# A change to a kernel

A Trainium2 kernel in Tile for eight cores. Each change is traced through the code before it is run; then its result is given, and at the end why.

## The inputs

From the reference program:

~~~python
kernel_name = 'mk_adj_resnorm_d4_adj_r2_63b20f'
~~~

The reference program's inputs, by name, type and shape, before any split over the cores:

~~~text
x: bfloat16 [64, 128, 128]
adj: bfloat16 [64, 128, 128]
L0_gnn_W: bfloat16 [128, 256]
L0_gnn_b: bfloat16 [128]
L1_gnn_W: bfloat16 [128, 128]
L1_gnn_a: bfloat16 [256]
L2_gnn_weight: bfloat16 [128, 128]
L2_gnn_bias: bfloat16 [128]
L3_gnn_W1: bfloat16 [256, 128]
L3_gnn_b1: bfloat16 [128]
L3_gnn_W2: bfloat16 [128, 128]
L3_gnn_b2: bfloat16 [128]
L3_gnn_gamma: bfloat16 [128]
L3_gnn_beta: bfloat16 [128]
~~~

## The kernel

This version passes the check below.

~~~python
from concourse import mybir, bass
from concourse.masks import make_identity
BF = mybir.dt.bfloat16
F32 = mybir.dt.float32
AF = mybir.ActivationFunctionType
ALU = mybir.AluOpType
X = mybir.AxisListType.X
NB = 8
PCH = frozenset(c for c in range(2, 64) if (c % 2 == 0 and c not in (16, 18)) or c % 16 == 13)
FB = 7
NA = 6
EPS = 1e-5
def input_shard_spec():
    s = ("core_a", "core_b", "hbm")
    return {"x": (s, None, None), "adj": (s, None, None)}
def kernel(tc, ins, outs):
    nc = tc.nc
    V, S, G, T = nc.vector, nc.scalar, nc.gpsimd, nc.tensor
    out = outs[0]
    from contextlib import ExitStack
    with ExitStack() as es:
        cp = es.enter_context(tc.tile_pool(name="const", bufs=1))
        wp = es.enter_context(tc.tile_pool(name="work", bufs=2))
        kp = es.enter_context(tc.tile_pool(name="keep", bufs=4))
        bp = es.enter_context(tc.tile_pool(name="mf", bufs=17))
        mp = es.enter_context(tc.tile_pool(name="mt", bufs=4))
        dp = es.enter_context(tc.tile_pool(name="dram", bufs=5, space=bass.MemoryType.DRAM))
        sp = es.enter_context(tc.tile_pool(name="sq", bufs=6))
        yp = es.enter_context(tc.tile_pool(name="yps", bufs=3, space=bass.MemoryType.PSUM))
        ap = es.enter_context(tc.tile_pool(name="aps", bufs=1, space=bass.MemoryType.PSUM))
        pp = es.enter_context(tc.tile_pool(name="pps", bufs=1, space=bass.MemoryType.PSUM))
        E = mybir.EngineType
        es.enter_context(tc.manual_schedule(engines={E.PE, E.Activation, E.DVE, E.Pool}))
        st_ = {"startup": True}
        def psum(shape, dt=F32):
            if st_["startup"]:
                return yp.tile(shape, dt, name="pre", tag="y")
            return pp.tile(shape, dt, name="pre", tag="pre")
        S.preload_act_table_set("natural_log_exp_and_others")
        xs = cp.tile([128, NB, 128], BF, name="xs")
        adj = cp.tile([128, NB, 128], BF, name="adj")
        w0 = cp.tile([128, 256], BF, name="w0")
        b0r = cp.tile([1, 128], BF, name="b0r")
        w1 = cp.tile([128, 129], BF, name="w1")
        a_bc = cp.tile([128, 256], BF, name="a_bc")
        w2 = cp.tile([128, 128], BF, name="w2")
        b2l_bc = cp.tile([128, 128], BF, name="b2l_bc")
        w31 = cp.tile([128, 2, 128], BF, name="w31")
        w32 = cp.tile([128, 128], BF, name="w32")
        b31r = cp.tile([1, 128], BF, name="b31r")
        rows = cp.tile([128, 3, 128], BF, name="rows")
        cols = cp.tile([128, 2], BF, name="cols")
        D = nc.sync.dma_start
        def bc(ap, n):
            return ap.unsqueeze(0).broadcast_to([128, n])
        S.dma_start(out=w0[:], in_=ins["L0_gnn_W"][:, :])
        xT = cp.tile([128, NB, 128], BF, name="xT")
        aT = cp.tile([128, NB, 128], BF, name="aT")
        def loadT(dst, src, lo, hi):
            nc.sync.dma_start_transpose(out=dst[:, lo:hi, :].rearrange("p b n -> p (b n)"), in_=src[lo:hi].rearrange("b n d -> (b n) d"))
        loadT(xT, ins["x"], 0, 2)
        S.dma_start(out=adj[:, 0:2, :], in_=ins["adj"][0:2].rearrange("b n d -> n b d"))
        S.dma_start(out=xs[:, 0:2, :], in_=ins["x"][0:2].rearrange("b n d -> n b d"))
        loadT(aT, ins["adj"], 0, 2)
        D(out=b0r[:], in_=ins["L0_gnn_b"][:].unsqueeze(0))
        D(out=w1[:, 0:128], in_=ins["L1_gnn_W"][:, :])
        D(out=a_bc[:], in_=bc(ins["L1_gnn_a"][:], 256))
        D(out=w2[:], in_=ins["L2_gnn_weight"][:, :])
        D(out=b2l_bc[:], in_=bc(ins["L2_gnn_bias"][:], 128))
        D(out=xs[:, 2:NB, :], in_=ins["x"][2:NB].rearrange("b n d -> n b d"))
        D(out=adj[:, 2:NB, :], in_=ins["adj"][2:NB].rearrange("b n d -> n b d"))
        loadT(xT, ins["x"], 2, NB)
        loadT(aT, ins["adj"], 2, NB)
        D(out=w31[:], in_=ins["L3_gnn_W1"][:, :].rearrange("(t h) k -> h t k", t=2))
        D(out=b31r[:], in_=ins["L3_gnn_b1"][:].unsqueeze(0))
        D(out=w32[:], in_=ins["L3_gnn_W2"][:, :])
        for k, nme in enumerate(["L3_gnn_b2", "L3_gnn_gamma", "L3_gnn_beta"]):
            D(out=rows[:, k, :], in_=bc(ins[nme][:], 128))
        with nc.allow_non_contiguous_dma(reason="bias columns"):
            D(out=cols[:, 0:1], in_=ins["L3_gnn_b1"][:].unsqueeze(1))
            D(out=cols[:, 1:2], in_=ins["L3_gnn_b2"][:].unsqueeze(1))
        ident = cp.tile([128, 128], BF, name="ident")
        make_identity(nc, ident[:])
        ones1 = cp.tile([1, 128], BF, name="ones1")
        V.memset(ones1[:], 1.0)
        onesd = cp.tile([128, 128], BF, name="onesd")
        V.memset(onesd[:], 1.0 / 128)
        sel = cp.tile([128, 128], BF, name="sel")
        V.memset(sel[:], 0.0)
        V.memset(sel[:, 63:64], 1.0 / 128)
        epsc = cp.tile([128, 1], F32, name="epsc")
        V.memset(epsc[:], EPS)
        wab = cp.tile([128, 256], BF, name="wab")
        warep = cp.tile([128, 2, 128], BF, name="warep")
        w2c = cp.tile([128, 128], BF, name="w2c")
        w2g = cp.tile([128, 128], BF, name="w2g")
        b2cg = cp.tile([128, 128], BF, name="b2cg")
        b2col = cp.tile([128, 1], F32, name="b2col")
        b2bf = cp.tile([128, 1], BF, name="b2bf")
        b2sq = cp.tile([128, 120], BF, name="b2sq")
        V.memset(b2sq[:], 0.0)
        w2cT = cp.tile([128, 128], BF, name="w2cT")
        wM = cp.tile([128, 128], BF, name="wM")
        v2 = cp.tile([128, 1], F32, name="v2")
        deg = cp.tile([128, NB], F32, name="deg")
        rdeg = cp.tile([128, NB], F32, name="rdeg")
        dis = cp.tile([128, NB], F32, name="dis")
        def setup_l0():
            p = psum([128, 2, 128], BF)
            T.transpose(p[:, 0, :], w0[:, 0:128], ident[:])
            T.transpose(p[:, 1, :], w0[:, 128:256], ident[:])
            S.copy(wab[:], p[:].rearrange("p a b -> p (a b)"))
        def setup_l1():
            tmpa = cp.tile([128, 2, 128], F32, name="tmpa")
            V.tensor_tensor(tmpa[:], w1[:, 0:128].unsqueeze(1).broadcast_to([128, 2, 128]),
                            a_bc[:].rearrange("p (t o) -> p t o", t=2), ALU.mult)
            wa = cp.tile([128, 2], F32, name="wa")
            V.reduce_sum(wa[:], tmpa[:], axis=X)
            V.tensor_copy(w1[:, 128:129], wa[:, 1:2])
            V.tensor_copy(warep[:], wa[:].unsqueeze(2).broadcast_to([128, 2, 128]))
        def setup_l3():
            mean2 = cp.tile([128, 2], F32, name="mean2")
            V.reduce_sum(mean2[:, 0:1], w32[:], axis=X)
            V.reduce_sum(mean2[:, 1:2], rows[:, 0, :], axis=X)
            V.tensor_scalar(mean2[:], mean2[:], 1.0 / 128, None, ALU.mult)
            V.tensor_scalar(w2c[:], w32[:], mean2[:, 0:1], None, ALU.subtract)
            V.scalar_tensor_tensor(w2g[:], w32[:], mean2[:, 0:1], rows[:, 1, :], ALU.subtract, ALU.mult)
            V.scalar_tensor_tensor(b2cg[:], rows[:, 0, :], mean2[:, 1:2], rows[:, 1, :], ALU.subtract, ALU.mult)
            V.tensor_scalar(b2col[:], cols[:, 1:2], mean2[:, 1:2], None, ALU.subtract)
            V.tensor_copy(b2bf[:], b2col[:])
            V.tensor_tensor(b2sq[:, 56:64], b2col[:].broadcast_to([128, 8]), b2col[:].broadcast_to([128, 8]), ALU.mult)
        def setup_gram():
            p = psum([128, 128], BF)
            T.transpose(p[:], w2c[:], ident[:])
            S.copy(w2cT[:], p[:])
            p = psum([128, 129])
            T.matmul(p[:, 0:128], w2cT[:], w2cT[:], start=True, stop=True)
            T.matmul(p[:, 128:129], w2cT[:], b2bf[:], start=True, stop=True)
            S.copy(wM[:], p[:, 0:128])
            S.mul(v2[:], p[:, 128:129], 2.0)
        def setup_deg(sl):
            n = sl.stop - sl.start
            V.reduce_sum(deg[:, sl], adj[:, sl, :], axis=X)
            V.reciprocal(rdeg[:, sl], deg[:, sl])
        def setup_dis():
            d1 = cp.tile([128, NB], F32, name="d1")
            V.tensor_scalar(d1[:], deg[:], 1.0, None, ALU.add)
            z1 = cp.tile([128, NB], F32, name="z1")
            V.tensor_scalar(z1[:], d1[:], 0.0, None, ALU.is_equal)
            V.tensor_tensor(d1[:], d1[:], z1[:], ALU.add)
            S.activation(d1[:], d1[:], AF.Ln)
            S.activation(d1[:], d1[:], AF.Exp, scale=-0.5)
            V.tensor_scalar(z1[:], z1[:], -1.0, 1.0, ALU.mult, ALU.add)
            V.tensor_tensor(dis[:], d1[:], z1[:], ALU.mult)
        def ln_stats(r):
            st = wp.tile([128, 6], F32, name="st")
            V.bn_stats(st[:], r)
            mv = wp.tile([128, 2], F32, name="mv")
            V.bn_aggr(mv[:], st[:])
            return mv
        def ln_rstd(mv):
            rs = wp.tile([128, 1], F32, name="rs")
            S.activation(rs[:], mv[:, 1:2], AF.Ln, bias=epsc[:, 0:1])
            S.activation(rs[:], rs[:], AF.Exp, scale=-0.5)
            return rs
        def ln_apply(outap, r, mv, rs):
            V.tensor_scalar(outap, r, mv[:, 0:1], rs[:, 0:1], ALU.subtract, ALU.mult)
        def pair_ln_stats(r, mv, nb):
            st = [wp.tile([128, 6], F32, name=f"st{j}") for j in range(nb)]
            for j in range(nb):
                V.bn_stats(st[j][:], r[:, j, :])
            for j in range(nb):
                V.bn_aggr(mv[:, j, :], st[j][:])
        def pair_rstd(mv, nb):
            rs = wp.tile([128, nb], F32, name="rs2", tag=f"rs2_{nb}")
            S.activation(rs[:], mv[:, :, 1], AF.Ln, bias=epsc[:, 0:1])
            S.activation(rs[:], rs[:], AF.Exp, scale=-0.5)
            return rs
        def pair_apply(o, r, mv, rs, nb):
            for j in range(nb):
                V.tensor_scalar(o[:, j, :], r[:, j, :], mv[:, j, 0:1], rs[:, j:j + 1], ALU.subtract, ALU.mult)
        def prelude(b0, nb):
            bs = range(b0, b0 + nb)
            x = xs[:, b0:b0 + nb, :]
            def transposed(a, name):
                aT = wt([128, nb, 128], name, tag="xT")
                if b0 >= 4:
                    nc.sync.dma_start_transpose(out=aT[:], in_=a[:].rearrange("p b d -> p (b d)"))
                    yield "P5"
                    return aT
                yield "P"
                p = psum([128, nb, 128], BF)
                for j in range(nb):
                    T.transpose(p[:, j, :], a[:, j, :], ident[:])
                yield "E"
                S.copy(aT[:], p[:])
                yield "P"
                return aT
            def wt(shape, name, dt=BF, tag=None):
                return wp.tile(shape, dt, name=name, tag=f"{tag or name}_{nb}")
            def kt(shape, name, dt=BF):
                return kp.tile(shape, dt, name=name, tag=f"{name}_{nb}", bufs=3 if nb == 2 else 2)
            p = psum([128, nb, 256])
            for j in range(nb):
                T.matmul(p[:, j, :], xT[:, b0 + j, :], wab[:], start=True, stop=False)
                T.matmul(p[:, j, 0:128], ones1[:], b0r[:], start=False, stop=True)
            yield "E"
            pu = wt([128, nb, 256], "pu")
            V.tensor_copy(pu[:, :, 128:256], p[:, :, 128:256])
            S.copy(pu[:, :, 0:128], p[:, :, 0:128])
            yield "P"
            p = psum([128, nb, 128])
            for j, b in enumerate(bs):
                T.matmul(p[:, j, :], adj[:, b, :], pu[:, j, 128:256], start=True, stop=True)
            yield "E"
            t = wt([128, nb, 128], "t")
            for j, b in enumerate(bs):
                V.scalar_tensor_tensor(t[:, j, :], p[:, j, :], rdeg[:, b:b + 1], pu[:, j, 0:128], ALU.mult, ALU.add)
            r = wt([128, nb, 128], "r")
            V.scalar_tensor_tensor(r[:], t[:], 0.0, x, ALU.max, ALU.add)
            mv = wt([128, nb, 2], "mv2", F32)
            pair_ln_stats(r, mv, nb)
            yield "E"
            rs = pair_rstd(mv, nb)
            yield "E2"
            x1 = wt([128, nb, 128], "x1")
            pair_apply(x1, r, mv, rs, nb)
            x1T = yield from transposed(x1, "x1T")
            p = psum([128, nb, 129])
            for j in range(nb):
                T.matmul(p[:, j, :], x1T[:, j, :], w1[:], start=True, stop=True)
            yield "E"
            sj = wt([128, nb], "sj", F32)
            V.tensor_copy(sj[:], p[:, :, 128])
            hx = wt([128, nb, 129], "hx")
            V.memset(hx[:, :, 128:129], 1.0)
            S.copy(hx[:, :, 0:128], p[:, :, 0:128])
            yield "P"
            p = psum([128, nb, 2, 128])
            for j in range(nb):
                T.matmul(p[:, j, 1, :], warep[:, 1, :], x1T[:, j, :], start=True, stop=True)
                T.matmul(p[:, j, 0, :], warep[:, 0, :], x1T[:, j, :], start=True, stop=True)
            yield "EH"
            sm = wt([128, nb], "sm", F32)
            V.reduce_max(sm[:], p[:, :, 1, :], axis=X)
            s8 = wt([128, 2, nb], "s8", F32)
            V.tensor_scalar(s8[:, 0, :], sm[:], 0.8, None, ALU.mult)
            V.tensor_scalar(s8[:, 1, :], sm[:], -0.8, None, ALU.mult)
            pq = wt([128, 2, nb], "pq", F32)
            V.tensor_tensor(pq[:, 0, :], sj[:], sm[:], ALU.subtract)
            V.tensor_scalar(pq[:, 1, :], pq[:, 0, :], 0.2, None, ALU.mult)
            yield "E"
            AB = wt([128, nb, 2, 128], "AB")
            S.activation(pq[:], pq[:], AF.Exp)
            for j in range(nb):
                S.activation(AB[:, j, 0, :], p[:, j, 0, :], AF.Exp, scale=0.8, bias=s8[:, 0, j:j + 1])
                S.activation(AB[:, j, 1, :], p[:, j, 0, :], AF.Exp, scale=-0.8, bias=s8[:, 1, j:j + 1])
            yield "P"
            p = psum([128, nb, 128])
            for j in range(nb):
                T.matmul(p[:, j, :], aT[:, b0 + j, :], hx[:, j, 0:128], start=True, stop=True)
            yield "E"
            for j in range(nb):
                for h in range(2):
                    V.tensor_scalar(AB[:, j, h, :], AB[:, j, h, :], 1.0, pq[:, h, j:j + 1], ALU.min, ALU.mult)
            ET = wt([128, nb, 128], "ET")
            V.tensor_tensor(ET[:], AB[:, :, 0, :], AB[:, :, 1, :], ALU.max)
            aw = wt([128, nb, 128], "aw")
            (S.copy if nb == 1 else V.tensor_copy)(aw[:], p[:])
            yield "P"
            p = psum([128, nb, 129])
            for j in range(nb):
                T.matmul(p[:, j, :], ET[:, j, :], hx[:, j, :], start=True, stop=True)
            yield "E"
            rd = wt([128, nb], "rd", F32)
            V.reciprocal(rd[:], p[:, :, 128])
            o = wt([128, nb, 128], "o", tag="t")
            for j in range(nb):
                V.scalar_tensor_tensor(o[:, j, :], p[:, j, 0:128], rd[:, j:j + 1], aw[:, j, :], ALU.mult, ALU.add)
            r1 = wt([128, nb, 128], "r1")
            V.scalar_tensor_tensor(r1[:], o[:], 0.2, o[:], ALU.mult, ALU.max)
            r = wt([128, nb, 128], "r")
            V.tensor_tensor(r[:], r1[:], x1[:], ALU.add)
            mv = wt([128, nb, 2], "mv2", F32)
            pair_ln_stats(r, mv, nb)
            yield "E"
            rs = pair_rstd(mv, nb)
            yield "E2"
            x2 = wt([128, nb, 128], "x2")
            pair_apply(x2, r, mv, rs, nb)
            x2T = yield from transposed(x2, "x2T")
            p = psum([128, nb, 128])
            for j in range(nb):
                T.matmul(p[:, j, :], x2T[:, j, :], w2[:], start=True, stop=True)
            yield "E"
            xb = wt([128, nb, 128], "xb")
            V.tensor_tensor(xb[:], x2[:], b2l_bc[:].unsqueeze(1).broadcast_to([128, nb, 128]), ALU.add)
            s = wt([128, nb, 128], "s", tag="ET")
            for j, b in enumerate(bs):
                S.activation(s[:, j, :], p[:, j, :], AF.Copy, scale=dis[:, b:b + 1])
            yield "P"
            p = psum([128, nb, 128])
            for j in range(nb):
                T.matmul(p[:, j, :], aT[:, b0 + j, :], s[:, j, :], start=True, stop=False)
                T.matmul(p[:, j, :], ident[:], s[:, j, :], start=False, stop=True)
            yield "E"
            r = wt([128, nb, 128], "r")
            for j, b in enumerate(bs):
                V.scalar_tensor_tensor(r[:, j, :], p[:, j, :], dis[:, b:b + 1], xb[:, j, :], ALU.mult, ALU.add)
            mv = wt([128, nb, 2], "mv2", F32)
            pair_ln_stats(r, mv, nb)
            yield "E"
            rs = pair_rstd(mv, nb)
            yield "E2"
            x3 = kt([128, nb, 128], "x3")
            pair_apply(x3, r, mv, rs, nb)
            x3T = yield from transposed(x3, "x3T")
            p = psum([128, 2, nb, 128])
            T.matmul(p[:, 0, :, :], w31[:, 0, :], x3T[:], start=True, stop=True)
            T.matmul(p[:, 1, :, :], w31[:, 1, :], x3T[:], start=True, stop=True)
            yield "E"
            hjT = kt([128, nb, 128], "hjT")
            V.tensor_copy(hjT[:], p[:, 1, :, :])
            up = kt([128, nb, 128, 2], "up")
            S.activation(up[:], p[:, 0, :, :].unsqueeze(3).broadcast_to([128, nb, 128, 2]), AF.Identity, bias=cols[:, 0:1])
            for j, b in enumerate(bs):
                st_[b] = dict(x3=x3[:, j, :], aT=aT[:, b0 + j, :], up=up[:, j, :, :], hjT=hjT[:, j, :])
            if FB in bs:
                yield "P"
                ph = psum([128, 2, 128])
                T.matmul(ph[:], x3T[:, FB - b0, :], w31[:], start=True, stop=False)
                T.matmul(ph[:, 0, :], ones1[:], b31r[:], start=False, stop=True)
                yield "E"
                uh = cp.tile([128, 2, 128], BF, name="uh")
                S.copy(uh[:], ph[:])
                ud = dp.tile([128, 128], BF, name="ud")
                D(out=ud[:], in_=uh[:, 0, :])
                nhj = cp.tile([128, 128], BF, name="nhj")
                G.tensor_scalar(nhj[:], uh[:, 1, :], -1.0, None, ALU.mult)
                st_[FB].update(ud=ud, hj=uh[:, 1, :], nhj=nhj)
        mfs = {}
        def mf_load(f):
            q = f % 8
            mf = bp.tile([128, 16, 128], BF, name="mfF", bufs=3) if q < 3 else bp.tile([128, 16, 128], BF, name="mf")
            D(out=mf[:], in_=st_[FB]["ud"][q * 16:(q + 1) * 16, :].unsqueeze(0).broadcast_to([128, 16, 128]))
            mfs[f] = mf
        def f_chunk(f):
            V.tensor_tensor(mfs[f][:], mfs[f][:], st_[FB]["nhj"][:].unsqueeze(1).broadcast_to([128, 16, 128]), ALU.max)
        mts, sqs = {}, {}
        def is_p(c):
            return c in PCH
        def p_chunk(c):
            d = st_[c // 8]
            q = c % 8
            mT = mp.tile([128, 16, 128], BF, name="mTp", bufs=5)
            G.tensor_tensor(
                mT[:], d["hjT"].unsqueeze(1).broadcast_to([128, 16, 128]),
                d["up"][:, q * 16:(q + 1) * 16, 0:1].broadcast_to([128, 16, 128]), ALU.add)
            mts[c] = mT
        def a_add(c, lo=0, hi=16):
            if is_p(c):
                return
            d = st_[c // 8]
            q = c % 8 * 16
            if lo == 0:
                mts[c] = mp.tile([128, 16, 128], BF, name="mT")
            V.tensor_tensor(
                mts[c][:, lo:hi, :].rearrange("p i (j t) -> p i j t", t=2),
                d["hjT"].rearrange("p (j t) -> p j t", t=2).unsqueeze(1).broadcast_to([128, hi - lo, 64, 2]),
                d["up"][:, q + lo:q + hi, :].unsqueeze(2).broadcast_to([128, hi - lo, 64, 2]), ALU.add)
        def a_relu(c, lo=0, hi=16):
            mT = mts[c]
            V.tensor_scalar(mT[:, lo:hi, :], mT[:, lo:hi, :], 0.0, None, ALU.max)
            if c // 8 != FB and hi == 16:
                mf = bp.tile([128, 16, 128], BF, name="mf")
                nc.sync.dma_start_transpose(out=mf[:], in_=mT[:].rearrange("p i j -> p (i j)"))
                mfs[c] = mf
        def is_m(t):
            return t % 16 in (3, 10) and 32 < t < 16 * (NB - 1)
        def b_half(t):
            y = yp.tile([128, 8, 128], F32, name="y", tag="y")
            for k in range(2):
                q = t % 2 * 8 + k * 4
                T.matmul(y[:, k * 4:(k + 1) * 4, :].rearrange("p a b -> p (a b)"), wM[:] if is_m(t) else w2c[:],
                         mts[t // 2][:, q:q + 4, :].rearrange("p a b -> p (a b)"), start=True, stop=True)
            return y
        def sq_half(t, y):
            sqs[t] = sp.tile([128, 8, 128], BF, name="sq")
            S.activation(sqs[t][:], y[:], AF.Square, bias=b2col[:, 0:1])
        def m_dot(t, y):
            sqs[t] = sp.tile([128, 8, 128], BF, name="sqm", bufs=2)
            q = t % 2 * 8
            V.scalar_tensor_tensor(sqs[t][:], y[:], v2[:, 0:1], mts[t // 2][:, q:q + 8, :], ALU.add, ALU.mult)
        vz = ap.tile([128, 2, 2, 128], F32, name="vz")
        dtimes = {}
        for t in range(16 * NB):
            dtimes.setdefault(t + (5 if is_m(t) else 4 if t % 16 == 0 and t < 16 * (NB - 1) else 3), []).append(t)
        dorder = [t for u in sorted(dtimes) for t in dtimes[u]]
        dfirst = {next(t for t in dorder if t // 16 == b) for b in range(NB - 1)}
        dlast = {[t for t in dorder if t // 16 == b][-1] for b in range(NB - 1)}
        dfirst |= set(range(16 * (NB - 1), 16 * NB, 4))
        dlast |= set(range(16 * (NB - 1) + 3, 16 * NB, 4))
        vlast = []
        def var_of(b):
            return vz[:, b % 2, 0, :] if b < NB - 1 else vlast[0][:]
        def d_half(t):
            b, hc = divmod(t, 16)
            var = var_of(b)
            sq = sqs.pop(t)
            W = 64 if b < NB - 1 else 32
            if is_m(t):
                o = hc * 8 // W * W
                T.matmul(var[:, o:o + W], onesd[:], b2sq[:, 56 - hc * 8 + o:56 + W - hc * 8 + o], start=t in dfirst, stop=False)
            for k in range(8):
                i = hc * 8 + k
                o = i // W * W
                T.matmul(var[:, o:o + W], sq[:, k, :], sel[:, 63 - i + o:63 + W - i + o],
                         start=(t in dfirst and k == 0 and not is_m(t)), stop=(t in dlast and k == 7))
        def w_1(b, lo=0, hi=128):
            d = st_[b]
            if lo == 0:
                d["ve"] = wp.tile([128, 128], F32, name="ve")
                d["w"] = kp.tile([128, 128], BF, name="w")
            V.tensor_scalar(d["ve"][:, lo:hi], var_of(b)[:, lo:hi], 0.0, None, ALU.max)
        def w_2(b, lo=0, hi=128):
            d = st_[b]
            ve = d["ve"][:, lo:hi]
            S.activation(ve, ve, AF.Ln, bias=epsc[:, 0:1])
            S.activation(ve, ve, AF.Exp, scale=-0.5)
            V.tensor_tensor(d["w"][:, lo:hi], ve, d["aT"][:, lo:hi], ALU.mult)
        def g_half(b, h, fresh=True):
            d = st_[b]
            w, mf = d["w"], mfs[b * 8 + h // 2]
            z = vz[:, b % 2, 1, :]
            if b == FB:
                T.matmul(z[:, h * 8:(h + 1) * 8], d["hj"], w[:, h * 8:(h + 1) * 8], start=True, stop=False)
            for k in range(8):
                i = h * 8 + k
                T.matmul(z[:, i:i + 1], mf[:, h % 2 * 8 + k, :], w[:, i:i + 1],
                         start=(fresh and b != FB), stop=(fresh and (b != FB or k == 7)))
        xA = cp.tile([128, NA, 128], BF, name="xA")
        xB = cp.tile([128, NB - NA, 128], BF, name="xB")
        evA = cp.tile([128, 8, NA, 128], BF, name="evA")
        evB = [cp.tile([128, 8, 128], BF, name=f"evB{k}") for k in range(NB - NA)]
        outv = out[:, :, :].rearrange("(r b) n d -> n r b d", b=NB)
        def send(k, cc):
            ev, src = (evA[:], xA[:]) if k == 0 else (evB[k - 1][:], xB[:, k - 1, :])
            pat = "R p b f -> S p R b f" if k == 0 else "R p f -> S p R f"
            cc.remote_dma_broadcast_einops(ev, src, remote_sem=cc.sems[k], repeat=pat)
            cc.wait_inc(cc.sems[k], 16, acquire=[ev])
            if k == 0:
                for b in range(NA):
                    D(out=outv[:, :, b, :], in_=evA[:, :, b, :])
            else:
                D(out=outv[:, :, NA + k - 1, :], in_=ev)
        def final(b, cc):
            d = st_[b]
            zT = wp.tile([128, 128], BF, name="zT")
            S.copy(zT[:], vz[:, b % 2, 1, :])
            yield "P"
            p = psum([128, 128])
            T.matmul(p[:], zT[:], w2g[:], start=True, stop=False)
            T.matmul(p[:], d["w"][:], b2cg[:], start=False, stop=False)
            T.matmul(p[:], d["aT"], rows[:, 2, :], start=False, stop=True)
            yield "E"
            r = wp.tile([128, 128], BF, name="rf")
            V.tensor_tensor(r[:], p[:], d["x3"], ALU.add)
            mv = ln_stats(r[:])
            yield "E"
            rs = ln_rstd(mv)
            yield "E"
            ln_apply(xA[:, b, :] if b < NA else xB[:, b - NA, :], r[:], mv, rs)
            if b >= NA:
                send(b - NA + 1, cc[0])
        class Runner:
            total = 0
            def __init__(self, gen, kind, at, fast=False):
                self.gen, self.kind, self.at, self.fast = gen, kind, at, fast
                self.held, self.last = 0, None
            def step(self, kind, t, limit=2):
                if self.kind is None or self.kind[0] != kind or t < self.at:
                    return
                if kind == "P":
                    need = 1
                    if Runner.total + need > limit:
                        return
                    self.held = need
                    Runner.total += need
                was = self.kind
                self.kind = next(self.gen, None)
                if self.kind is None:
                    print("DONE", t, Runner.total)
                if kind == "E" and was != "EH":
                    Runner.total -= self.held
                    self.held = 0
                gaps = {"PP": 1, "PE": 1, "EP": 0} if self.fast else {
                    "PE": 2, "PEH": 2, "EP": 0, "EE": 2, "EHE": 2, "EE2": 2, "E2P": 1, "E2P5": 4}
                self.at = t + gaps.get(f"{was}{self.kind}", 1)
                self.last = kind
        live = [Runner(prelude(0, 1), "P", 0)]
        setup_l0()
        setup_deg(slice(0, 2))
        n = 0
        while live[0].kind is not None:
            for kind in "PE":
                for rn in live:
                    if rn.kind and rn.kind[0] == kind and live[0].kind is not None:
                        rn.step(kind, 10 ** 6, 99)
                        rn.at = 0
            if n == 1:
                live.append(Runner(prelude(1, 1), "P", 0, True))
                setup_l1()
            if n == 4:
                setup_deg(slice(2, NB))
                setup_dis()
            if n == 8:
                setup_l3()
            if n == 11:
                setup_gram()
                live.append(Runner(prelude(2, 2), "P", 0, True))
            n += 1
        print("DONE n", n, Runner.total)
        live = live[1:]
        st_["startup"] = False
        ftime = {}
        for q in range(8):
            ftime.setdefault(92 + q * 4 if q < 3 else 111 + 2 * (q - 3), []).append(8 * FB + q)
        TC = 123
        t7 = 16 * (NB - 1)
        GN = (1, 2, 1, 2, 1, 2, 2, 2, 1, 1, 1, 0, 0, 0, 0, 0)
        GL = {t7 + 14 + k: (2 * k, 2 * k + 1) for k in range(4)}
        GL[t7 + 19] = tuple(range(8, 12))
        GL[t7 + 22] = tuple(range(12, 16))
        WL = {t7 + 12: (0, 64), t7 + 16: (64, 96), t7 + 20: (96, 128)}
        for c in range(6):
            if is_p(c):
                p_chunk(c)
        a_add(0, 0, 8)
        a_add(0, 8, 16)
        a_relu(0, 0, 8)
        a_add(1)
        a_relu(0, 8, 16)
        a_relu(1)
        a_relu(2)
        ys = {0: b_half(0), 1: b_half(1)}
        t = 0
        cc = []
        while t < 16 * NB + 8 or live:
            if t == TC:
                c0 = es.enter_context(tc.collective(replica_groups=[list(range(8))],
                                                    shared_outs=[evA[:]] + [e[:] for e in evB], sems=NB - NA + 1))
                cc.append(c0)
                send(0, c0)
            if t % 2 == 0 and t // 2 + 6 < 64 and is_p(t // 2 + 6):
                p_chunk(t // 2 + 6)
            if t + 6 in ftime:
                mf_load(ftime[t + 6][0])
            if t < 128 and not is_m(t):
                sq_half(t, ys.pop(t))
            b, h = divmod(t - 19, 16)
            if 0 <= b < NB - 1 and h < 2:
                (w_1, w_2)[h](b)
            if t in WL:
                w_1(NB - 1, *WL[t])
            if t - 1 in WL:
                w_2(NB - 1, *WL[t - 1])
            if is_m(t - 1):
                m_dot(t - 1, ys.pop(t - 1))
            for rn in live:
                rn.step("E", t)
            if t // 2 + 3 < 64:
                c = t // 2 + 3
                if t % 2 == 0:
                    a_add(c)
                if t % 2 == (0 if is_p(c) else 1):
                    a_relu(c)
            if t + 2 < 128:
                ys[t + 2] = b_half(t + 2)
            if t == t7:
                vlast.append(yp.tile([128, 128], F32, name="vl", tag="y"))
            b, h = divmod(t - 23, 16)
            if 0 <= b < NB - 1:
                for k in range(sum(GN[:h]), sum(GN[:h + 1])):
                    g_half(b, k, t >= t7 + 3)
            for u in dtimes.get(t, ()):
                d_half(u)
            for h in GL.get(t, ()):
                g_half(NB - 1, h)
            for f in ftime.get(t, ()):
                f_chunk(f)
            if t in (0, 31):
                live.append(Runner(prelude(4 + t // 15, 2), "P", t))
            b, h = divmod(t - 23, 16)
            if (h == 11 and 0 <= b < NB - 1) or t == t7 + 22:
                b = min(b, NB - 1) if t != t7 + 22 else NB - 1
                live.append(Runner(final(b, cc), "E", t + 1))
            for rn in live:
                rn.step("P", t, 1)
            live = [rn for rn in live if rn.kind is not None]
            t += 1
~~~

## The check

Each version is built for the chip and then run in the instruction-level simulator with its race detector on. The run must end, and the outputs must be finite and agree with the reference within bounds. A version can fail by a data race, a semaphore race, a deadlock, NaN or inf, wrong values, a read of memory that it has not written, or a refusal by the build. The simulator fills memory that was never written with NaN and refuses most reads of bytes that still belong to an earlier tile. Tile gives a tile its slot at its first write; tiles of one tag take their slots in the order in which the code first writes them, while other ready work may be reordered; a deadlock over slots is found when the kernel is built. The race detector takes semaphore waits and drains, with what follows from them, as order. Queue order serves between TensorE's matmuls and transposes, except in the row-tile case below; on another engine it does not order a compute instruction's write after an earlier compute instruction's read, whatever the distance. It also counts as data races, when nothing orders them, two engines on one PSUM bank and 32-partition quadrant, reads included; two matmuls from different row tiles of one tiling mode into one bank and quadrant; and two Pool instructions in which different Q7 cores both read or both write the same 16 partitions, the cores being counted from each operand's start partition. A wait on an engine's compute instruction covers its earlier compute instructions. Most reads of SBUF or PSUM bytes last written under another tensor's name are refused, padding included.

## Change 1, to the kernel above

~~~diff
--- before.py
+++ after.py
@@ -363,7 +363,7 @@
             d = st_[c // 8]
             q = c % 8 * 16
             if lo == 0:
-                mts[c] = mp.tile([128, 16, 128], BF, name="mT")
+                mts[c] = mp.tile([128, 16, 128], BF, name="mT", bufs=5)
             V.tensor_tensor(
                 mts[c][:, lo:hi, :].rearrange("p i (j t) -> p i j t", t=2),
                 d["hjT"].rearrange("p (j t) -> p j t", t=2).unsqueeze(1).broadcast_to([128, hi - lo, 64, 2]),
@@ -421,13 +421,13 @@
             if lo == 0:
                 d["ve"] = wp.tile([128, 128], F32, name="ve")
                 d["w"] = kp.tile([128, 128], BF, name="w")
-            V.tensor_scalar(d["ve"][:, lo:hi], var_of(b)[:, lo:hi], 0.0, None, ALU.max)
+            ve = d["ve"][:, lo:hi]
+            S.activation(ve, var_of(b)[:, lo:hi], AF.Relu)
+            S.activation(ve, ve, AF.Ln, bias=epsc[:, 0:1])
+            S.activation(ve, ve, AF.Exp, scale=-0.5)
         def w_2(b, lo=0, hi=128):
             d = st_[b]
-            ve = d["ve"][:, lo:hi]
-            S.activation(ve, ve, AF.Ln, bias=epsc[:, 0:1])
-            S.activation(ve, ve, AF.Exp, scale=-0.5)
-            V.tensor_tensor(d["w"][:, lo:hi], ve, d["aT"][:, lo:hi], ALU.mult)
+            V.tensor_tensor(d["w"][:, lo:hi], d["ve"][:, lo:hi], d["aT"][:, lo:hi], ALU.mult)
         def g_half(b, h, fresh=True):
             d = st_[b]
             w, mf = d["w"], mfs[b * 8 + h // 2]
@@ -525,9 +525,9 @@
         ftime = {}
         for q in range(8):
             ftime.setdefault(92 + q * 4 if q < 3 else 111 + 2 * (q - 3), []).append(8 * FB + q)
-        TC = 123
+        TC = 126
         t7 = 16 * (NB - 1)
-        GN = (1, 2, 1, 2, 1, 2, 2, 2, 1, 1, 1, 0, 0, 0, 0, 0)
+        GN = (0, 2, 1, 2, 1, 2, 2, 2, 2, 1, 1, 0, 0, 0, 0, 0)
         GL = {t7 + 14 + k: (2 * k, 2 * k + 1) for k in range(4)}
         GL[t7 + 19] = tuple(range(8, 12))
         GL[t7 + 22] = tuple(range(12, 16))
@@ -557,9 +557,11 @@
                 mf_load(ftime[t + 6][0])
             if t < 128 and not is_m(t):
                 sq_half(t, ys.pop(t))
-            b, h = divmod(t - 19, 16)
-            if 0 <= b < NB - 1 and h < 2:
-                (w_1, w_2)[h](b)
+            b, h = divmod(t - 20, 16)
+            if 0 <= b < NB - 1 and h == 0:
+                w_1(b)
+            if 0 <= b < NB - 1 and h == 2:
+                w_2(b)
             if t in WL:
                 w_1(NB - 1, *WL[t])
             if t - 1 in WL:
@@ -593,7 +595,7 @@
             b, h = divmod(t - 23, 16)
             if (h == 11 and 0 <= b < NB - 1) or t == t7 + 22:
                 b = min(b, NB - 1) if t != t7 + 22 else NB - 1
-                live.append(Runner(final(b, cc), "E", t + 1))
+                live.append(Runner(final(b, cc), "E", t + (1 if b == NB - 1 else 3)))
             for rn in live:
                 rn.step("P", t, 1)
             live = [rn for rn in live if rn.kind is not None]
~~~

### Trace

1. Hunks in order.
 - `mT` in pool `mt` gets `bufs=5` instead of 4.
 - `w_1` now does Relu, Ln and Exp on ScalarE from `var_of(b)` into `ve`; `w_2` keeps only the DVE multiply into `w`.
 - `TC` goes from 123 to 126, which moves the collective and `send(0)`. `GN` is reshaped (columns of `vz[:, b%2, 1, :]`).
 - `w_1`/`w_2` for b < 7 move from t = 16b+19, 16b+20 to 16b+20, 16b+22.
 - `final` for b < 7 starts at t+3 instead of t+1.

2. SBUF space for the fifth `mT`, one tile being 16·128·2 = 4096 B. Tiles are padded to 32 B.
 - const: `xs`, `adj`, `xT`, `aT` 8192; `evA` 12288; `evB` 4096; `xA`+`xB` 2048; `tmpa` 1024; the remaining weights, rows and scalars 8608. Sum 36256.
 - mf: 17·4096 + 3·4096 = 81920. mt: 5·4096 + 5·4096 = 40960. sq: 6·2048 + 2·2048 = 16384.
 - work: the nb=1 tags 3840, the nb=2 tags 7424, the rest (`ve`, `zT`, `rf`, stats) 1184; 12448 doubled is 24896.
 - keep: `w` 1024, nb=1 2048, nb=2 6144, total 9216.
 - Total 36256 + 81920 + 40960 + 16384 + 24896 + 9216 = 209632 B. The Trainium skill's SBUF page gives about 208 KiB usable, which is 212992 B. It fits with 3360 B left; small builder constants are not visible, so a little risk remains.

3. Are the new `w_1` operands legal? `S.activation(ve, var_of(b)[:, lo:hi], AF.Relu)` reads fp32 PSUM and writes fp32 SBUF, which ScalarE may do. Relu is a filler function in every table set by the skill's ScalarE page, so the preloaded log-and-exp set holds it. Relu equals the old max with 0; Ln with `epsc` stays finite. The new RAW chain on `ve` within ScalarE, and ScalarE to DVE, runs on tracked tiles, so Tile emits the waits. Closed.

4. Does `w_1` read a finished var? For b=0, the last `d_half` is u=15 at t=18; `w_1(0)` at 20 follows. u=16 carries start for b=1 and has delay 4, so it is at t=20, but `d_half` stands later in the loop body than `w_1`. It writes the other parity anyway. Middle b=3: 66, then 68. Last b=6: u=111 at 114, `w_1` at 116. For b=7, windows end at 122, 126 and 130, and are read at 124, 128 and 132. Same-bank pairs between engines are serialized by Tile. Closed.

5. Is `w` written before `g_half` reads it? New `GN` is 0,2,1,2,1,2,2,2,2,1,1: sum 16, so every half is issued, ending at h=10. First read for b is 16b+24, and `w_2` is at 16b+22. For b=7: columns 0–63 written at 125 and read from 126; 64–95 at 129 and 131; 96–127 at 133 and 134. Closed.

6. Written-bits of the `vz` bank. z columns for b < 6 go with start False and need clear bits. The start of var b+1 at 16b+20 clears the whole bank's bits, and z(b) spans 16b+24 to 16b+33. The next start is at 16b+36, so z(b) does not cut into a var whose start comes in the middle. z matmuls there carry no start, so the running var sum keeps its bits. For b=6 `fresh` is True (t from 120), and var 6 finished at 114 while var 7 lives in `vlast`. `g_half(7, h)` issues its 8-column start and its adds as one run in PE order. Closed.

7. `final` now reads z(b) at 16b+37, after the start matmul of var b+2 at 16b+36. Is z lost? The skill's PSUM page says such a matmul clears bits only, not data, and its output is `vz[:, b%2, 0, 0:64]`. z(b+2) begins at 16b+56. z(6) is read at 133 and z(7) occupies the other parity. Closed.

8. Do the later finals stall a prelude past its first use (limit 1 on "P")? By hand: prelude(2) ends near t=16; prelude(4) takes P at 4, 6, 16, 17, 21, 23, 33, 34, 44 and ends at 45; chunk 32 needs it at t=52. Prelude(6) takes P at 31 and 33. `final(0)` gets P at 38, both before and after the change. Prelude(6) continues at 46, 47, 51, 53, 63, 64, 74, 75 and ends at 77. `final(1)` wants P at 53 but the older runner comes first, so it goes at 55; `final(2)` at 69 meets nobody. Chunk 48 needs block 6 at t=84, `mf_load` needs `ud` at 86. No missing key.

9. `TC`=126: all of `xA` must be written. `final(5)` is created at 114, E and P at 117, then E 119, 121, and `ln_apply` at 123. `send(0)` at 126 reads written bytes. `final(6)` runs 133, 135, 137, 139; `final(7)` 135 to 141; `cc[0]` exists by then, and sends 1 and 2 keep their order. The single `pps` slot is read at 135 by `final(6)` before `final(7)` fills it, the E loop coming before the P loop. The semaphores per send are unchanged.

10. Slot deadlock: `mf` has 17 slots. Chunk 8b+m is released at 16b+24, 26, 27, 28, 29, 30, 31, 33; chunk 8b+m+17 first needs the slot from 16b+28+2m. For m=0 that is 24 against 28, for m=7 33 against 42. The FB loads at 105 to 113 reuse chunks 39 to 43, released by 97 to 108. `ve` has 2 slots, with uses 16 apart until 116 and 124. `vlast` keeps its place among the y tiles; it still takes its slot at 115, and no y comes after its last read. `w` has 4 slots, each dead well before its fourth successor. Every release precedes its reuse in program order.

11. DMA transposes end near t=105, so moving the remote send later brings none next to it. Closed.

12. Forecast: no fault survives. The riskiest new access is the delayed z read after the bank's bits were cleared; data is kept, which closes it. The residual doubt is the 3360 B SBUF margin. The version is expected to pass.

Verdict before the run: it passes the check (chance of passing: 87 in 100).

### Result

The version passed the check.

## Why change 1 passed

A near version read memory that it had not written, or went out of bounds:

~~~text
concourse.bass_interp.WorkerFailure: Worker process crashed during simulation: 1 (exit code 1), 2 (exit code 1), 3 (exit code 1), 4 (exit code 1), 5 (exit code 1), 7 (exit code 1), 8 (exit code 1)
Worker 1 raised RuntimeError: Attempt to read data for sbuf tensor xA_193 (id: 40) accessed memory that's partially uninitialized
(The other workers' errors are in this exception's `raised`, and on stderr.)
~~~

From that version to this one:

~~~diff
--- before.py
+++ after.py
@@ -526,5 +526,5 @@
         for q in range(8):
             ftime.setdefault(92 + q * 4 if q < 3 else 111 + 2 * (q - 3), []).append(8 * FB + q)
-        TC = 123
+        TC = 126
         t7 = 16 * (NB - 1)
         GN = (0, 2, 1, 2, 1, 2, 2, 2, 2, 1, 1, 0, 0, 0, 0, 0)
~~~

The place that could most easily have broken is the first broadcast's source. `final(5)` is created at t = 114, where `h == 11` and b = 5. The change starts it at `t + (1 if b == NB - 1 else 3)`, that is 117. It takes E and P at 117, then E at 119, 121 and 123, and the last E runs `ln_apply(xA[:, b, :] if b < NA else ...)` for b = 5. In the passing kernel the start was 115, so that write came at 121, before `TC = 123`.

In the loop body `if t == TC:` with `send(0, c0)` stands before `rn.step("E", t)`. With the later start and `TC = 123`, `send(0)` is therefore traced ahead of the write of `xA[:, 5, :]` in the same trip, and Tile takes the read as coming first. The near version differs only in that line, and its message reports `xA_193` "partially uninitialized": blocks 0 to 4 written, block 5 not. The message does not name the reading instruction, but the broadcast of `xA[:]` in `send(0)` is the only read of `xA` in the code.

`TC = 126` puts the send three trips after the write, so Tile orders the read behind it. The rule comes from the code's order and the message: every write of the source must be issued before the send that reads it. `final(6)` and `final(7)` call their own `send` after `ln_apply`.

On a chip. No chip run of this version is shown, and a pass in the simulator leaves that open.

The trace in hindsight. The forecast was right. Step 9 decided it: `ln_apply` at 123, `send(0)` at 126.

Step 8, "takes P at 4, 6, 16, 17, 21, 23, 33, 34, 44 and ends at 45": by the printed gaps and the limit of 1, with the default of 1 from `P5` to `E`, it is 5, 7, 17, 18, 22, 24, 35, 36, 48, ending at 49, before t = 52. "continues at 46, 47, 51, 53, 63, 64, 74, 75 and ends at 77": 43, 44, 49, 51, 61, 62, 72, 73, ending at 75. "so it goes at 55": `final(1)` gets P at 53, since prelude(6) releases its own in the E loop of that trip.

Step 10, "reuse chunks 39 to 43, released by 97 to 108": the load at 105 precedes chunk 55's transpose, so chunks 38 and 40 to 43, released 95 to 108.

The result settles step 2's 3360 B doubt.

To carry over. When a change delays the stage that fills a send's source, recount the trip of the last write against the trip of the send, including which stands first within one trip.
